# A change to a kernel

A Trainium2 kernel in raw Bass. Each change is traced through the code before it is run; then its result is given, and at the end why.

## The inputs

From the reference program:

~~~python
kernel_name = 'mk_conv_seq_d2_conv_nchw256_r4_1c3e29'
~~~

The reference program's inputs, by name, type and shape:

~~~text
x: float32 [32, 64, 16, 16]
L0_conv_gamma: float32 [64]
L0_conv_beta: float32 [64]
L1_conv_tm1_w: float32 [4, 64, 3, 3]
L1_conv_tm1_b: float32 [4]
L1_conv_tr1_w: float32 [2, 64, 3, 3]
L1_conv_tr1_b: float32 [2]
L1_conv_dcn1_w: float32 [64, 64, 3, 3]
L1_conv_bn1_g: float32 [64]
L1_conv_bn1_b: float32 [64]
L1_conv_tm2_w: float32 [4, 64, 3, 3]
L1_conv_tm2_b: float32 [4]
L1_conv_tr2_w: float32 [2, 64, 3, 3]
L1_conv_tr2_b: float32 [2]
L1_conv_dcn2_w: float32 [64, 64, 3, 3]
L1_conv_bn2_g: float32 [64]
L1_conv_bn2_b: float32 [64]
~~~

## The kernel

This version passes the check below. Parts that the changes do not touch are left out, as marked.

~~~python
from contextlib import ExitStack
from itertools import accumulate
import concourse.bass as bass
from concourse import mybir
F32 = mybir.dt.float32
F16 = mybir.dt.float16
U32 = mybir.dt.uint32
ALU = mybir.AluOpType
ACT = mybir.ActivationFunctionType
P = 128
B, C, H, W = 32, 64, 16, 16
HW = H * W
PAIRS = B // 2
TAPS = 9
HALVES = HW // P
ROWS_PER_CHUNK = P // W
PH, PW = H + 2, W + 2
OFFS = 6
TILE_COLS = 32
TAP_ROWS = 2 * OFFS
ROW_STEP = 10
TAP_ROW = [4 + k for k in range(TAPS)]
CENTRE = TAPS // 2
WC_COLS = (TAPS - 1) * TAP_ROWS + TILE_COLS
SP_TAPS = (4, 1, 7, 3)
POOL_TAPS = (0, 2, 5, 6, 8)
EPS = 1e-5
X_CHUNKS = 4
CHUNK_PAIRS = PAIRS // X_CHUNKS
GROUP = 2
JOIN_PAIRS = (1, 2, 2, 2, 2, 2, 2, 2, 1)
JOINS = [slice(sum(JOIN_PAIRS[:j]), sum(JOIN_PAIRS[:j + 1])) for j in range(len(JOIN_PAIRS))]
BLOCK_TAPS = 3
BLOCKS = TAPS // BLOCK_TAPS
ACT_TAPS = 2
ROW_CODES, COL_CODES, COARSE, REST = slice(0, 8), slice(8, 24), slice(24, 28), slice(28, 32)
FEATS = 32
BLOCK_ROWS = BLOCK_TAPS * FEATS
BLOCK_COLS = BLOCK_TAPS * C
SLOTS = 4
SLICES = HW // C
SLICE_BLOCKS = BLOCKS * SLICES
SPOTS = SLICE_BLOCKS * BLOCK_TAPS
PLACES = 4 * SPOTS
SLICE_PLACES = PLACES // SLICES
PLACE_SCALE = 32.0
ROUND_TO_EVEN_PLACE = PLACE_SCALE * 1.5 * 2.0 ** 24
ROUND_TO_QUARTER = 1.5 * 2.0 ** 21
WEIGHT_UNIT = 2.0 / PLACE_SCALE ** 2
FEAT_OPS = 15
FEAT_OP_NEEDS = {2: 1, 3: 2, 4: 2, 5: 2, 6: 3, 7: 6, 8: 5, 9: 7, 10: 5, 11: 9, 12: 8, 13: 8, 14: 11, 15: 14}
FIRST_OPS, NEXT_OPS = range(1, 8), range(8, FEAT_OPS + 1)
PIXEL_ROWS = (slice(0, 3), slice(P - 3, P))
BN_OPS = 7
CONST_SIZES = dict(ident=P, fold=P, combine=2 * SLICE_PLACES, combine_taps=SLICE_PLACES, combine_pixels=SLICE_PLACES, iota=C, edges=2)
CONST_ENDS = list(accumulate(CONST_SIZES.values()))
CONSTS = {name: (end - size, end) for (name, size), end in zip(CONST_SIZES.items(), CONST_ENDS)}
CONST_COLS = CONST_ENDS[-1]
CODES = 16
CONST16_COLS = 3 * P + CODES
def wait(eng, sem, value):
    if isinstance(value, int) and value <= 0:
        return
    eng.wait_ge(sem, value)
def for_pairs(eng, first, body):
    body(first, 0, 0)
    body(first + 1, 1, 1)
    with eng.Fori(1, PAIRS // 2 - 2) as i:
        body(2 * i + first, 0, None)
        body(2 * i + first + 1, 1, None)
    for t in range(PAIRS - 4, PAIRS):
        body(first + t, t % 2, t)
def program(nc, x, consts, consts16, conv_w, conv_b, dcn_w, vecs, out):
    x_dram = x.rearrange("(t i) c h w -> (i c) t (h w)", i=2)
    out_dram = out.rearrange("(t i) c h w -> (i c) t (h w)", i=2)
    with ExitStack() as ctx:
        def sb(name, shape, dt=F32):
            return ctx.enter_context(nc.sbuf_tensor(name, shape, dt))
        def ps(name, shape, dt=F32):
            return ctx.enter_context(nc.psum_tensor(name, shape, dt))
        def sem(name):
            return ctx.enter_context(nc.semaphore(name))
# ... lines 83 to 87 left out
        bc = sb("bc", [P, 2])
        bc_centre = sb("bc_centre", [P, 2])
        wz = sb("wz", [P, 2, HALVES, TAPS * C])
        vec = sb("vec", [P, 6])
        xflat = [sb(f"xflat{i}", [P, HW]) for i in range(2)]
        xpad = [sb(f"xpad{i}", [P, PH, PW]) for i in range(2)]
        conv_sb = sb("conv_sb", [P, HW])
        moved = sb("moved", [P, HW])
        place = sb("place", [P, SPOTS, 2, 2])
        near = sb("near", [P, SPOTS, 2, 2], F16)
        dist = sb("dist", [P, SPOTS, 2, 2])
# ... lines 99 to 106 left out
        S = sb("S", [P, 2, HALVES, BLOCK_TAPS, 2 * HW])
        Z = sb("Z", [P, 2, 2, HALVES, BLOCK_COLS])
# ... lines 109 to 136 left out
        acc_ps = ps("acc_ps", [P, 2, 512])
        side_ps = ps("side_ps", [P, 2, HW])
# ... lines 139 to 149 left out
        place_ps = side_ps[:, 1, 0:PLACES].rearrange("p (n s k) -> p n s k", s=SLICES, k=4 * BLOCK_TAPS)
        halves = (slice(0, C), slice(C, P))
# ... lines 152 to 157 left out
        pixels_in = sem("pixels_in")
        weights_in = sem("weights_in")
        cleared = sem("cleared")
# ... lines 161 to 179 left out
        pe_gate = sem("pe_gate")
        conv_done = sem("conv_done")
        conv_copied = sem("conv_copied")
        shifted_by_sp = sem("shifted_by_sp")
        shifted_by_pool = sem("shifted_by_pool")
        masked = sem("masked")
        mask_gate = sem("mask_gate")
        places_done = sem("places_done")
# ... lines 188 to 212 left out
        block = ctx.enter_context(nc.Block())
        def by_taps(T, layer):
            return T - 1 - 2 * layer
        def turned(T):
            return 16 * (T + 1)
        turned_ps = (acc_ps[:, 0, 0:2 * P], acc_ps[:, 1, 0:2 * P])
        def move_taps(eng, taps, shifted):
            for k in taps:
                by = (k // 3 - 1) * W + k % 3 - 1
                rows = slice(TAP_ROW[k], TAP_ROW[k] + (TAP_ROWS - 1) * ROW_STEP + 1, ROW_STEP)
                eng.dma_start(moved[rows, max(0, -by):HW - max(0, by)],
                              conv_sb[rows, max(0, by):HW + min(0, by)]).then_inc(shifted, 16)
        @block.sync
        def _(sp):
            for g in range(X_CHUNKS):
                chunk = slice(g * CHUNK_PAIRS, (g + 1) * CHUNK_PAIRS)
                sp.dma_start(xs[:, chunk, :], x_dram[:, chunk, :]).then_inc(x_in[g], 16)
                if g == 0:
                    sp.dma_start(ident, consts[:, 0:CONSTS["fold"][0]]).then_inc(ident_in, 16)
            sp.wait_ge(x_in[X_CHUNKS - 2], 16)
            sp.dma_start(cst[:, CONSTS["fold"][0]:CONST_COLS], consts[:, CONSTS["fold"][0]:CONST_COLS]).then_inc(consts_in, 16)
            sp.dma_start(cst16[:, :], consts16).then_inc(consts16_in, 16)
            def shift(T, layer, after_places=False):
                sp.wait_ge(masked, by_taps(T, layer))
                sp.sem_inc(turn_gate, 1)
                if after_places:
                    sp.wait_ge(places_done, T)
                move_taps(sp, SP_TAPS, shifted_by_sp)
            def turn_feats(T, parity, first_slice=0):
                sp.wait_ge(feat_step, FEAT_OPS * (T + 1))
                sp.sem_inc(turn_gate, 1)
                wait(sp, built, BLOCKS * (T - 1))
                sp.sem_inc(turn_gate, 1)
                sp.dma_start_transpose(feat_rows[:, parity, first_slice:, :],
                                       feats[:, first_slice:, :, :].rearrange("p n j f -> p (n j f)")).then_inc(feats_turned, 16)
            sp.wait_ge(cleared, 8)
            for rows in PIXEL_ROWS:
                sp.dma_start(moved[rows, :], consts[rows, CONST_COLS:CONST_COLS + HW]).then_inc(pixels_in, 16)
            for layer in range(2):
                first = PAIRS * layer
                turn_feats(first, 0, SLICES)
                shift(first + 2, layer)
                turn_feats(first + 1, 1)
                def body(T, parity, index):
                    if index is None or index < PAIRS - 3:
                        shift(T + 3, layer, index == 0)
                    if index is None or index < PAIRS - 2:
                        turn_feats(T + 2, parity)
                for t in range(PAIRS):
                    body(first + t, t % 2, t)
            for j, pairs in enumerate(JOINS):
                sp.wait_ge(rectified, j + 1)
                sp.dma_start(out_dram[:, pairs, :], raw[:, pairs, :]).then_inc(stored, 16)
            sp.wait_ge(stored, 16 * len(JOINS))
        @block.gpsimd
        def _(pool):
            pool.memset(bc[:, :], 0.0).then_inc(cleared, 1)
            pool.memset(bc_centre[:, :], 0.0).then_inc(cleared, 1)
            pool.memset(pick[:, :], 0.0).then_inc(cleared, 1)
            pool.memset(xpad[0][:, :, :], 0.0).then_inc(cleared, 1)
            pool.memset(xpad[1][:, :, :], 0.0).then_inc(cleared, 1)
            pool.memset(minus2[:, :], -2.0).then_inc(cleared, 1)
            pool.memset(moved[:, :], 0.0).then_inc(cleared, 1)
            pool.memset(feats[:, :, :, :].rearrange("p n j f -> p (n j f)"), 0.0).then_inc(cleared, 1)
            pool.wait_ge(cleared, 2)
            pool.dma_start(wc[:, :, :], conv_w).then_inc(weights_in, 16)
            for i in range(2):
                rows = slice(i * C, (i + 1) * C)
                pool.dma_start(vec[rows, :], vecs).then_inc(weights_in, 16)
                at = TAP_ROW[CENTRE] + i * OFFS * ROW_STEP
                pool.dma_start(bc_centre[at:at + (OFFS - 1) * ROW_STEP + 1:ROW_STEP, :], conv_b).then_inc(weights_in, 16)
                pool.dma_start(bc[i * OFFS:(i + 1) * OFFS, :], conv_b).then_inc(weights_in, 16)
            pool.wait_ge(x_in[X_CHUNKS - 2], 16)
            for i in range(2):
                rows = slice(i * C, (i + 1) * C)
                pool.dma_start(wz[rows, :, 0, :], dcn_w).then_inc(weights_in, 16)
            pool.wait_ge(consts_in, 16)
            pool.wait_ge(weights_in, 16 * 9)
# ... lines 291 to 293 left out
                pool.tensor_copy(by_block[:, layer, 1, :, act_cols], by_block[:, layer, 0, :, act_cols]).then_inc(wz_ready, 1)
                pool.tensor_scalar(by_block[:, layer, 1, :, dve_cols], by_block[:, layer, 0, :, dve_cols], -1.0, None,
                                   ALU.mult).then_inc(wz_ready, 1)
            def shift(T, layer, after_places=False):
                pool.wait_ge(conv_copied, T + 1)
                pool.sem_inc(mask_gate, 1)
                columns = conv_sb[:, :].rearrange("p (h w) -> p h w", w=W)[:, :, 0:W:W - 1]
                pool.tensor_tensor(columns, columns, edges.unsqueeze(1).broadcast_to([P, H, 2]), ALU.mult).then_inc(masked, 1)
                pool.wait_ge(masked, by_taps(T, layer))
                pool.sem_inc(mask_gate, 1)
                if after_places:
                    pool.wait_ge(places_done, T)
                move_taps(pool, POOL_TAPS, shifted_by_pool)
            def flatten(T, parity):
                wait(pool, padded, T + 1)
                pool.wait_ge(padded_by_dve, T // PAIRS + 1)
                wait(pool, z_done, BLOCKS * (T - 1))
                pool.sem_inc(pool_gate, 1)
                pool.tensor_copy(xflat[parity][:, :].rearrange("p (h w) -> p h w", w=W),
                                 xpad[parity][:, 1:H + 1, 1:W + 1]).then_inc(flattened, 1)
            for layer in range(2):
# ... lines 315 to 319 left out
                                           ALU.mult, ALU.add).then_inc(residual, 1)
                flatten(first, 0)
                flatten(first + 1, 1)
                shift(first + 2, layer)
                def body(T, parity, index):
                    if index == 0:
                        flatten(T + 2, parity)
                    if index < PAIRS - 3:
                        shift(T + 3, layer, index == 0)
                    if 0 < index < PAIRS - 2:
                        flatten(T + 2, parity)
                for t in range(PAIRS):
                    body(first + t, t % 2, t)
        @block.scalar
        def _(act):
            def copy_turned(j):
                act.wait_ge(xn_turned, j + 1)
                if j >= 2:
                    act.wait_ge(gram_step, j - 1)
                act.activation(xn_t[:, j % 2, :], build_ps[:, j % 2, :], ACT.Copy).then_inc(xn_t_ready, 1)
            def norm(g):
                chunk = slice(g * CHUNK_PAIRS, (g + 1) * CHUNK_PAIRS)
                act.wait_ge(stat_step, 4 * (g + 1))
                act.activation(rinv[:, chunk], sums[:, 1, chunk], ACT.Sqrt).then_inc(norms, 1)
# ... lines 344 to 355 left out
            def pad(T, parity, t, layer, lines=H):
                wait(act, conv_done, T - 1)
                wait(act, flattened, T - 1)
                inner = xpad[parity][:, 1:lines + 1, 1:W + 1]
                if layer == 0:
                    act.activation(inner, xs[:, t, 0:lines * W].rearrange("p (h w) -> p h w", w=W), ACT.Identity,
                                   bias=shift0[:, bass.ds(t, 1)], scale=scale0[:, bass.ds(t, 1)]).then_inc(padded, 1)
                else:
                    act.activation(inner, raw[:, t, 0:lines * W].rearrange("p (h w) -> p h w", w=W), ACT.Relu,
                                   bias=bshift[:, 0:1], scale=bscale[:, 0:1]).then_inc(padded, 1)
            def copy_conv(T, layer, bank):
                wait(act, conv_done, T + 1)
                wait(act, places_done, T)
                if bank == 1:
                    for n, copied in ((0, conv_half), (1, conv_copied)):
                        act.activation(conv_sb[:, n * P:(n + 1) * P], acc_ps[:, 1, n * P:(n + 1) * P], ACT.Identity,
                                       bias=bc[:, layer:layer + 1]).then_inc(copied, 1)
                    return
                act.activation(conv_sb[:, :], acc_ps[:, 0, 0:HW], ACT.Identity, bias=bc[:, layer:layer + 1]).then_inc(conv_copied, 1)
            def copy_taps(T, layer, after_shift=False):
                wait(act, conv_done, T + 1)
                if after_shift:
                    wait(act, shifted_by_sp, 16 * len(SP_TAPS) * by_taps(T - 1, layer))
                    wait(act, shifted_by_pool, 16 * len(POOL_TAPS) * by_taps(T - 1, layer))
                else:
                    wait(act, places_done, T)
                act.activation(conv_sb[:, :], side_ps[:, 0, :], ACT.Identity,
                               bias=bc_centre[:, layer:layer + 1]).then_inc(conv_copied, 1)
            def copy_Z(T, parity, b):
                wait(act, z_done, BLOCKS * T + b + 1)
                act.activation(Z[:, (parity + b) % 2, :, :, :].rearrange("p i h c -> p i (h c)"),
                               z_ps[:, :, 0:HALVES * BLOCK_COLS], ACT.Copy).then_inc(z_copied, 1)
            def rectify(T, parity, b, halves_now=(0, 1)):
                wait(act, built, BLOCKS * T + b + 1)
                for half in halves_now:
                    act.activation(S[:, (parity + b) % 2, half, 0:ACT_TAPS, :], build_ps[:, 0:ACT_TAPS, :], ACT.Relu,
                                   bias=minus2[:, :], scale=1.0 if half == 0 else -1.0).then_inc(S_by_act, 1)
            def keep_sums(T):
                wait(act, sampled, BLOCKS * (T + 1))
                wait(act, raw_ready, T)
                act.activation(lower_sums[:, :], acc_ps[:, 1, 0:HW], ACT.Copy).then_inc(lower_kept, 1)
            def rectify_first_half(T):
                wait(act, built, BLOCKS * T + 1)
                for j, ready in ((0, first_tap), (1, S_by_act)):
                    act.activation(S[:, 0, 0, j, :], build_ps[:, j, :], ACT.Relu, bias=minus2[:, :]).then_inc(ready, 1)
            for layer in range(2):
                first = PAIRS * layer
                if layer == 0:
                    act.wait_ge(norm0_ready, 1)
                    act.wait_ge(cleared, 8)
                    act.wait_ge(weights_in, 16 * 9)
                else:
                    act.wait_ge(bn_dve, 5)
# ... lines 409 to 418 left out
                act.activation(feat_rows[:, 0, 0:2, :].rearrange("p n q -> p (n q)"), turned_ps[0],
                               ACT.Copy).then_inc(rows_by_act, 1)
                rectify_first_half(first)
                copy_taps(first + 2, layer)
                rectify(first, 0, 0, (1,))
                pad(first + 3, 1, 3, layer)
                def body(T, parity, index):
                    last = index == PAIRS - 1
                    if index is None or 1 < index < PAIRS - 3:
                        pad(T + 3, 1 - parity, T + 3 - first, layer)
                    if index != 0:
                        keep_sums(T - 1)
                    if index == 1:
                        copy_taps(T + 3, layer)
                    rectify(T, parity, 1)
                    if index == 0:
                        copy_Z(T, parity, 2)
                        pad(T + 4, parity, T + 4 - first, layer)
                        copy_taps(T + 3, layer, True)
                        rectify(T, parity, 2)
                    else:
                        copy_Z(T, parity, 1)
                        if index is None or 1 < index < PAIRS - 3:
                            copy_taps(T + 3, layer)
                        rectify(T, parity, 2)
                        copy_Z(T, parity, 2)
                    if not last:
                        rectify(T + 1, 1 - parity, 0)
                        copy_Z(T + 1, 1 - parity, 0)
# ... lines 448 to 452 left out
            for j, pairs in enumerate(JOINS):
                act.wait_ge(joined, j + 1)
                act.activation(raw[:, pairs, :], raw[:, pairs, :], ACT.Relu, bias=bshift[:, 1:2]).then_inc(rectified, 1)
        @block.tensor
        def _(pe):
            pe.wait_ge(ident_in, 16)
            def keep_busy(count):
                for n in range(count):
                    pe.matmul(build_ps[:, BLOCK_TAPS - 1, 0:P], ident, ident, start=True, stop=True, skip_group_check=True)
            keep_busy(10)
            def turn(j):
                if j == PAIRS // 2 - 1:
                    pe.wait_ge(xn_by_dve, 2 * (X_CHUNKS + 1))
                else:
                    pe.wait_ge(xn_by_act if j % 2 else xn_by_dve, 2 * (j // 2 + 1))
                if j >= 2:
                    pe.wait_ge(xn_t_ready, j - 1)
# ... lines 470 to 475 left out
            def gram(j):
                pe.wait_ge(xn_t_ready, j + 1)
                for q in range(4):
                    for i in range(2):
                        at = q * P + i * C
                        slab = xn_t[:, j % 2, at:at + C]
                        mm = pe.matmul(acc_ps[i * C:(i + 1) * C, 0, 0:C], slab, slab, start=(j == 0 and q == 0),
                                       stop=(j == PAIRS // 2 - 1 and q == 3))
                mm.then_inc(gram_step, 1)
# ... lines 485 to 493 left out
            pe.wait_ge(setup_dve, 8)
            pe.transpose(side_ps[:, 1, 0:P], pick[:, :], ident).then_inc(gram_step, 1)
            pe.wait_ge(setup_dve, 9)
            pe.wait_ge(sums_ready, X_CHUNKS)
            pe.matmul(side_ps[:, 0, 0:2 * PAIRS], pick_t[:, :], sums[:, :, :].rearrange("p a t -> p (a t)"),
                      start=True, stop=True).then_inc(gram_step, 1)
            keep_busy(7)
            pe.wait_ge(weights_in, 16 * 9)
            pe.wait_ge(wz_ready, 4)
            pe.wait_ge(consts16_in, 16)
            def conv(T, parity, layer, out):
                wait(pe, padded, T + 1)
                for k in range(TAPS):
                    dy, dx = k // 3, k % 3
                    for g in range(4) if k == TAPS - 1 else (k % 4,):
                        rows = (slice(g * H // 4, (g + 1) * H // 4) if k == TAPS - 1 else slice(0, H))
                        mm = pe.matmul(out[32 * g:32 * g + 32, rows.start * W:rows.stop * W], wc[:, layer, k * TAP_ROWS:k * TAP_ROWS + TILE_COLS],
                                       xpad[parity][:, rows.start + dy:rows.stop + dy, dx:dx + W],
                                       start=(k < 4), stop=(k == TAPS - 1), skip_group_check=True)
                mm.then_inc(conv_done, 1)
            def conv_taps(T, parity, layer, places_read):
                wait(pe, padded, T + 1)
                wait(pe, feat_step, FEAT_OPS * places_read + 1)
                pe.sem_inc(pe_gate, 1)
                for i in range(2):
                    mm = pe.matmul(side_ps[halves[i], 0, :], wc[halves[i], layer, WC_COLS:WC_COLS + C],
                                   xpad[parity][halves[i], 1:H + 1, 1:W + 1], start=True, stop=True)
                mm.then_inc(conv_done, 1)
            def places_of_taps(T, layer):
                wait(pe, shifted_by_sp, 16 * len(SP_TAPS) * by_taps(T, layer))
                wait(pe, shifted_by_pool, 16 * len(POOL_TAPS) * by_taps(T, layer))
                pe.sem_inc(pe_gate, 1)
                for n in range(SLICES):
                    for i in range(2):
                        mm = pe.matmul(place_ps[halves[i], :, n, :], moved[halves[i], n * C:(n + 1) * C],
                                       combine_taps[halves[i], :], start=True, stop=True)
                mm.then_inc(places_done, 1)
            def turn_first(T):
                wait(pe, feat_step, FEAT_OPS * (T + 1))
                wait(pe, raw_ready, T)
                for n in range(SLICES):
                    mm = pe.matmul(turned_ps[n // 2][:, n % 2 * P:(n % 2 + 1) * P],
                                   feats[:, n, :, :].rearrange("p j f -> p (j f)"), ident16, start=True, stop=True)
                mm.then_inc(first_turned, 1)
            def places_of_pixels(T):
                wait(pe, feat_step, FEAT_OPS * (T - 1) + 1)
                pe.sem_inc(pe_gate, 1)
                for n in range(SLICES):
                    for i in range(2):
                        pe.matmul(place_ps[halves[i], :, n, :], moved[halves[i], n * C:(n + 1) * C],
                                  combine_pixels[halves[i], :], start=(n == 0), stop=False, skip_group_check=True)
            def places(T, conv_halves=0):
                if conv_halves:
                    wait(pe, conv_half, conv_halves)
                else:
                    wait(pe, conv_copied, T + 1)
                for n in range(SLICES):
                    if conv_halves and n == SLICES // 2:
                        wait(pe, conv_copied, T + 1)
                    for i in range(2):
                        mm = pe.matmul(place_ps[halves[i], :, n, :], conv_sb[:, n * C:(n + 1) * C],
                                       combine[:, i * SLICE_PLACES:(i + 1) * SLICE_PLACES], start=False, stop=True,
                                       skip_group_check=True)
                mm.then_inc(places_done, 1)
            def build(T, parity, b, layer, is_first=False, products=range(6)):
                if products[0] == 0:
                    if is_first and b == 0:
                        wait(pe, rows_by_act, layer + 1)
                        wait(pe, rows_by_dve, layer + 1)
                    elif b == (1 if is_first else 0):
                        wait(pe, feats_turned, turned(T))
                    wait(pe, S_by_act, HALVES * (BLOCKS * T + b))
                    wait(pe, S_by_dve, HALVES * (BLOCKS * T + b))
                    pe.sem_inc(pe_gate, 1)
                for n in products:
                    j, r, c = ((0, 0, 1), (2, 1, 0), (1, 0, 1), (1, 1, 0), (0, 0, 0), (2, 1, 1))[n]
                    mm = pe.matmul(build_ps[halves[c], j, :], masks[j % 2][halves[r], halves[c]],
                                   feat_rows[halves[r], parity, b * SLICES:(b + 1) * SLICES, :], start=True, stop=True)
                if products[-1] == 5:
                    mm.then_inc(built, 1)
            def weigh(T, parity, b, layer):
                if b == 0:
                    wait(pe, flattened, T + 1)
                wait(pe, z_copied, BLOCKS * T + b)
                pe.sem_inc(pe_gate, 1)
                for h in range(HALVES):
                    for i in range(2):
                        for c in range(2):
                            pixels = slice(h * P + c * C, h * P + (c + 1) * C)
                            mm = pe.matmul(z_ps[halves[c], i, h * BLOCK_COLS:(h + 1) * BLOCK_COLS],
                                           xflat[parity][halves[i], pixels],
                                           wz[halves[i], layer, h, b * BLOCK_COLS:(b + 1) * BLOCK_COLS], start=True, stop=True)
                mm.then_inc(z_done, 1)
            def sample(T, parity, b, products=range(6), first_taps=0):
                done = BLOCKS * T + b
                slot = (parity + b) % 2
                by_image = "p (n i q) -> p i n q"
                if b == 0:
                    wait(pe, upper_kept, T)
                    wait(pe, lower_kept, T)
                wait(pe, z_copied, done + 1)
                for n in products:
                    j, half = ((0, 0), (1, 0), (2, 0), (2, 1), (0, 1), (1, 1))[n]
                    if n == 0 and first_taps:
                        wait(pe, first_tap, first_taps)
                    elif n in (0, 4) or n == 1 and first_taps:
                        wait(pe, S_by_act, HALVES * done + half + 1)
                    elif j == ACT_TAPS:
                        wait(pe, S_by_dve, HALVES * done + half + 1)
                    if n in (0, 2, 3, 4) or n == 1 and first_taps:
                        pe.sem_inc(pe_gate, 1)
                    for g in range(2):
                        for i in range(2):
                            mm = pe.matmul(acc_ps[halves[i], g, 0:HW], Z[halves[g], slot, i, half, j * C:(j + 1) * C],
                                           S[halves[g], slot, half, j, :].rearrange(by_image, i=2, q=C)[:, i], start=(b == 0 and n == 0),
                                           stop=(b == BLOCKS - 1 and n == 5))
                if products[-1] == 5:
                    mm.then_inc(sampled, 1)
            for layer in range(2):
                first = PAIRS * layer
                if layer == 0:
                    pe.wait_ge(norm0_ready, 1)
                    pe.wait_ge(pixels_in, 16 * len(PIXEL_ROWS))
                else:
                    pe.wait_ge(bn_ready, 1)
                places_of_pixels(first)
                wait(pe, padded_by_dve, layer + 1)
                conv(first, 0, layer, acc_ps[:, 1, 0:HW])
                places(first, layer + 1)
                weigh(first, 0, 0, layer)
                conv(first + 1, 1, layer, acc_ps[:, 0, 0:HW])
                places_of_pixels(first + 1)
                places(first + 1)
                weigh(first, 0, 1, layer)
                turn_first(first)
                build(first, 0, 0, layer, True)
                conv_taps(first + 2, 0, layer, first + 1)
                def first_pair(T):
                    sample(T, 0, 0, range(4), layer + 1)
                    build(T, 0, 1, layer, True)
                    sample(T, 0, 0, range(4, 6))
                    weigh(T, 0, 2, layer)
                    conv_taps(T + 3, 1, layer, T + 1)
                    sample(T, 0, 1, range(4))
                    build(T, 0, 2, layer, True)
                    sample(T, 0, 1, range(4, 6))
                    wait(pe, conv_copied, T + 4)
                    places_of_taps(T + 2, layer)
                    sample(T, 0, 2, range(4))
                    build(T + 1, 1, 0, layer)
                    weigh(T + 1, 1, 0, layer)
                    sample(T, 0, 2, range(4, 6))
                def body(T, parity, index):
                    if index == 0:
                        first_pair(T)
                        return
                    last = index == PAIRS - 1
                    if index == 1:
                        conv_taps(T + 3, 1 - parity, layer, T + 1)
                    build(T, parity, 1, layer, products=range(4))
                    if index is None or index < PAIRS - 2:
                        places_of_taps(T + 2, layer)
                    build(T, parity, 1, layer, products=range(4, 6))
                    weigh(T, parity, 1, layer)
                    sample(T, parity, 0)
                    build(T, parity, 2, layer, products=range(4))
                    if index is None or 1 < index < PAIRS - 3:
                        conv_taps(T + 3, 1 - parity, layer, T + 2)
                    build(T, parity, 2, layer, products=range(4, 6))
                    weigh(T, parity, 2, layer)
                    sample(T, parity, 1)
                    if not last:
                        build(T + 1, 1 - parity, 0, layer)
                        weigh(T + 1, 1 - parity, 0, layer)
                    sample(T, parity, 2)
# ... lines 669 to 671 left out
                pe.wait_ge(bn_dve, BN_OPS * layer + 1)
                pe.matmul(side_ps[:, 1, 0:2], fold, bmv[:, :], start=True, stop=True).then_inc(bn_folded, 1)
                if layer == 0:
                    keep_busy(6)
        @block.vector
        def _(dve):
            def normalise(g, part):
                chunk = slice(g * CHUNK_PAIRS, (g + 1) * CHUNK_PAIRS)
                if part == 0:
                    dve.wait_ge(norms, g + 1)
                    dve.tensor_scalar(rinv[:, chunk], rinv[:, chunk], 1e-12, None, ALU.max).then_inc(rinv_step, 1)
                elif part == 1:
                    dve.wait_ge(rinv_step, 2 * g + 1)
# ... lines 685 to 710 left out
            dve.wait_ge(gram_step, PAIRS // 2)
            dve.tensor_scalar(gram_sb[:, :], acc_ps[:, 0, 0:C], 1.0 / B, None, ALU.mult).then_inc(setup_dve, 1)
            dve.wait_ge(consts_in, 16)
            dve.wait_ge(gram_step, PAIRS // 2 + 1)
            dve.tensor_copy(neg_cos[:, :], side_ps[:, 0, 0:C]).then_inc(setup_dve, 1)
            dve.wait_ge(setup_dve, 2)
            dve.scalar_tensor_tensor(out=neg_cos[:, :], in0=neg_cos[:, :], scalar=-1.0, in1=neg_cos[:, :],
                                     op0=ALU.mult, op1=ALU.min).then_inc(setup_dve, 1)
            dve.wait_ge(setup_dve, 3)
            dve.max(top8[:, :], neg_cos[:, :]).then_inc(setup_dve, 1)
            dve.wait_ge(setup_dve, 4)
            dve.max_index(top8_at[:, :], top8[:, :], neg_cos[:, :]).then_inc(setup_dve, 1)
            dve.wait_ge(setup_dve, 5)
            dve.tensor_copy(partner[:, :], top8_at[:, GROUP - 1:GROUP]).then_inc(setup_dve, 1)
            dve.wait_ge(setup_dve, 6)
            dve.wait_ge(cleared, 8)
            for i in range(2):
                rows = slice(i * C, (i + 1) * C)
                dve.tensor_scalar(pick[rows, rows], iota[rows, :], partner[rows, :], None, ALU.is_equal).then_inc(setup_dve, 1)
            dve.wait_ge(ident_in, 16)
            dve.wait_ge(gram_step, PAIRS // 2 + 2)
            dve.tensor_tensor(pick_t[:, :], side_ps[:, 1, 0:P], ident, ALU.add).then_inc(setup_dve, 1)
            dve.wait_ge(gram_step, PAIRS // 2 + 3)
            dve.tensor_scalar(gmean[:, 0, :], side_ps[:, 0, 0:PAIRS], -HW / 2.0 / (GROUP * HW), None, ALU.mult)
# ... lines 735 to 744 left out
            dve.wait_ge(weights_in, 16 * 9)
            dve.tensor_scalar(scale0[:, :], gstd[:, :], vec[:, 0:1], None, ALU.mult).then_inc(setup_dve, 1)
            dve.tensor_tensor(shift0[:, :], gmean[:, 0, :], gstd[:, :], ALU.mult).then_inc(setup_dve, 1)
            dve.wait_ge(setup_dve, 15)
            dve.tensor_scalar(shift0[:, :], shift0[:, :], vec[:, 0:1], vec[:, 1:2], ALU.mult, ALU.add).then_inc(norm0_ready, 1)
            def features(T, ops, layer, conv_ahead=False):
                done = FEAT_OPS * T
                in_line = "p t a e -> p (t a e)"
                by_axis = "p t a e -> p (t a) e"
                by_slot = "p (m j) f -> p m j f"
                for op in ops:
# ... lines 756 to 809 left out
                    ins.then_inc(feat_step, 1)
            def rectify(T, parity, b):
                wait(dve, built, BLOCKS * T + b + 1)
                slot = (parity + b) % 2
                dve.tensor_scalar(S[:, slot, 0, ACT_TAPS, :], build_ps[:, ACT_TAPS, :], -2.0, 0.0,
                                  ALU.add, ALU.max).then_inc(S_by_dve, 1)
                dve.tensor_scalar(S[:, slot, 1, ACT_TAPS, :], build_ps[:, ACT_TAPS, :], 2.0, 0.0,
                                  ALU.add, ALU.min).then_inc(S_by_dve, 1)
            def keep_sums(T, t):
                wait(dve, sampled, BLOCKS * (T + 1))
                dve.tensor_copy(raw[:, t, :], acc_ps[:, 0, 0:HW]).then_inc(upper_kept, 1)
                wait(dve, upper_kept, T + 1)
                wait(dve, lower_kept, T + 1)
                dve.tensor_tensor(raw[:, t, :], raw[:, t, :], lower_sums[:, :], ALU.add).then_inc(raw_ready, 1)
            def statistics(T, t):
                wait(dve, raw_ready, T + 1)
                dve.bn_stats(bstats[:, t, :], raw[:, t, :]).then_inc(stats_ready, 1)
            dve.wait_ge(consts16_in, 16)
            dve.wait_ge(cleared, 8)
            for layer in range(2):
                first = PAIRS * layer
                lower = xpad[0][:, 1 + H // 2:H + 1, 1:W + 1]
                lines = slice(HW // 2, HW)
                if layer == 0:
                    dve.wait_ge(norm0_ready, 1)
                    dve.wait_ge(cleared, 8)
                    dve.tensor_scalar(lower, xs[:, 0, lines].rearrange("p (h w) -> p h w", w=W), scale0[:, 0:1],
                                      shift0[:, 0:1], ALU.mult, ALU.add).then_inc(padded_by_dve, 1)
                else:
# ... lines 839 to 843 left out
                    dve.wait_ge(scaled, 1)
                    dve.tensor_scalar(lower, lower, 0.0, None, ALU.max).then_inc(padded_by_dve, 1)
                features(first, range(1, FEAT_OPS + 1), layer)
                features(first + 1, range(1, 2), layer)
# ... lines 848 to 851 left out
                features(first + 1, range(4, FEAT_OPS + 1), layer)
                def body(T, parity, index):
                    last = index == PAIRS - 1
                    has_second = index is None or index < PAIRS - 2
                    if index != 0:
                        keep_sums(T - 1, T - 1 - first)
                    rectify(T, parity, 1)
                    if index == 0:
                        rectify(T, parity, 2)
                        features(T + 2, FIRST_OPS, layer, True)
                        rectify(T + 1, 1 - parity, 0)
                        features(T + 2, NEXT_OPS, layer)
                        return
                    statistics(T - 1, T - 1 - first)
                    if has_second:
                        features(T + 2, FIRST_OPS, layer, index == 1)
                    rectify(T, parity, 2)
                    if has_second:
                        features(T + 2, NEXT_OPS, layer)
                    if not last:
                        rectify(T + 1, 1 - parity, 0)
# ... lines 873 to 904 left out
    def put(name, a):
        c[:, CONSTS[name][0]:CONSTS[name][1]] = a
    put("ident", np.eye(P))
    put("fold", part[:, None] % C == part[None, :] % C)
    taps = np.arange(TAPS).reshape(BLOCKS, BLOCK_TAPS, 1)
# ... lines 910 to 931 left out
    for rows in PIXEL_ROWS:
# ... lines 933 to 961 left out
def kernel(**inputs):
# ... lines 963 to 966 left out
    consts, consts16 = shape_constants()
# ... lines 968 to 982 left out
    for name, v in (("x", a["x"]), ("consts", consts), ("consts16", consts16), ("conv_w", conv_w), ("conv_b", conv_b),
# ... lines 984 to 986 left out
        args.append(nc.dram_tensor(f"in_{name}", v.shape, mybir.dt.from_np(v.dtype), kind="ExternalInput").ap())
    args.append(nc.dram_tensor("out_0", (B, C, H, W), F32, kind="ExternalOutput").ap())
# ... lines 989 to 991 left out
~~~

## The check

Each version is built for the chip and then run in the instruction-level simulator with its race detector on. The run must end, and the outputs must be finite and agree with the reference within bounds. A version can fail by a data race, a semaphore race, a deadlock, NaN or inf, wrong values, a read of memory that it has not written, or a refusal by the build. The simulator fills memory that was never written with NaN and refuses most reads of bytes that still belong to an earlier tile. The race detector takes semaphore waits and drains, with what follows from them, as order. Queue order serves between TensorE's matmuls and transposes, except in the row-tile case below; on another engine it does not order a compute instruction's write after an earlier compute instruction's read, whatever the distance. It also counts as data races, when nothing orders them, two engines on one PSUM bank and 32-partition quadrant, reads included; two matmuls from different row tiles of one tiling mode into one bank and quadrant; and two Pool instructions in which different Q7 cores both read or both write the same 16 partitions, the cores being counted from each operand's start partition. A wait on an engine's compute instruction covers its earlier compute instructions. Most reads of SBUF or PSUM bytes last written under another tensor's name are refused, padding included.

## Change 1, to the kernel above

~~~diff
--- before.py
+++ after.py
@@ -91,8 +91,8 @@
         vec = sb("vec", [P, 6])
         xflat = [sb(f"xflat{i}", [P, HW]) for i in range(2)]
         xpad = [sb(f"xpad{i}", [P, PH, PW]) for i in range(2)]
-        conv_sb = sb("conv_sb", [P, HW])
-        moved = sb("moved", [P, HW])
+        conv_sb = [sb(f"conv_sb{i}", [P, HW]) for i in range(2)]
+        moved = [sb(f"moved{i}", [P, HW]) for i in range(2)]
         place = sb("place", [P, SPOTS, 2, 2])
         near = sb("near", [P, SPOTS, 2, 2], F16)
         dist = sb("dist", [P, SPOTS, 2, 2])
@@ -180,8 +180,8 @@
         pe_gate = sem("pe_gate")
         conv_done = sem("conv_done")
         conv_copied = sem("conv_copied")
-        shifted_by_sp = sem("shifted_by_sp")
-        shifted_by_pool = sem("shifted_by_pool")
+        shifted_by_sp = [sem(f"shifted_by_sp{i}") for i in range(2)]
+        shifted_by_pool = [sem(f"shifted_by_pool{i}") for i in range(2)]
         masked = sem("masked")
         mask_gate = sem("mask_gate")
         places_done = sem("places_done")
@@ -213,15 +213,17 @@
         block = ctx.enter_context(nc.Block())
         def by_taps(T, layer):
             return T - 1 - 2 * layer
+        def shifts(T, parity, layer, taps):
+            return 8 * len(taps) * (T - parity - 2 * layer)
         def turned(T):
             return 16 * (T + 1)
         turned_ps = (acc_ps[:, 0, 0:2 * P], acc_ps[:, 1, 0:2 * P])
-        def move_taps(eng, taps, shifted):
+        def move_taps(eng, parity, taps, shifted):
             for k in taps:
                 by = (k // 3 - 1) * W + k % 3 - 1
                 rows = slice(TAP_ROW[k], TAP_ROW[k] + (TAP_ROWS - 1) * ROW_STEP + 1, ROW_STEP)
-                eng.dma_start(moved[rows, max(0, -by):HW - max(0, by)],
-                              conv_sb[rows, max(0, by):HW + min(0, by)]).then_inc(shifted, 16)
+                eng.dma_start(moved[parity][rows, max(0, -by):HW - max(0, by)],
+                              conv_sb[parity][rows, max(0, by):HW + min(0, by)]).then_inc(shifted[parity], 16)
         @block.sync
         def _(sp):
             for g in range(X_CHUNKS):
@@ -232,12 +234,10 @@
             sp.wait_ge(x_in[X_CHUNKS - 2], 16)
             sp.dma_start(cst[:, CONSTS["fold"][0]:CONST_COLS], consts[:, CONSTS["fold"][0]:CONST_COLS]).then_inc(consts_in, 16)
             sp.dma_start(cst16[:, :], consts16).then_inc(consts16_in, 16)
-            def shift(T, layer, after_places=False):
+            def shift(T, parity, layer):
                 sp.wait_ge(masked, by_taps(T, layer))
                 sp.sem_inc(turn_gate, 1)
-                if after_places:
-                    sp.wait_ge(places_done, T)
-                move_taps(sp, SP_TAPS, shifted_by_sp)
+                move_taps(sp, parity, SP_TAPS, shifted_by_sp)
             def turn_feats(T, parity, first_slice=0):
                 sp.wait_ge(feat_step, FEAT_OPS * (T + 1))
                 sp.sem_inc(turn_gate, 1)
@@ -245,17 +245,18 @@
                 sp.sem_inc(turn_gate, 1)
                 sp.dma_start_transpose(feat_rows[:, parity, first_slice:, :],
                                        feats[:, first_slice:, :, :].rearrange("p n j f -> p (n j f)")).then_inc(feats_turned, 16)
-            sp.wait_ge(cleared, 8)
-            for rows in PIXEL_ROWS:
-                sp.dma_start(moved[rows, :], consts[rows, CONST_COLS:CONST_COLS + HW]).then_inc(pixels_in, 16)
+            sp.wait_ge(cleared, 9)
+            for i in range(2):
+                for rows in PIXEL_ROWS:
+                    sp.dma_start(moved[i][rows, :], consts[rows, CONST_COLS:CONST_COLS + HW]).then_inc(pixels_in, 16)
             for layer in range(2):
                 first = PAIRS * layer
                 turn_feats(first, 0, SLICES)
-                shift(first + 2, layer)
+                shift(first + 2, 0, layer)
                 turn_feats(first + 1, 1)
                 def body(T, parity, index):
                     if index is None or index < PAIRS - 3:
-                        shift(T + 3, layer, index == 0)
+                        shift(T + 3, 1 - parity, layer)
                     if index is None or index < PAIRS - 2:
                         turn_feats(T + 2, parity)
                 for t in range(PAIRS):
@@ -272,7 +273,8 @@
             pool.memset(xpad[0][:, :, :], 0.0).then_inc(cleared, 1)
             pool.memset(xpad[1][:, :, :], 0.0).then_inc(cleared, 1)
             pool.memset(minus2[:, :], -2.0).then_inc(cleared, 1)
-            pool.memset(moved[:, :], 0.0).then_inc(cleared, 1)
+            pool.memset(moved[0][:, :], 0.0).then_inc(cleared, 1)
+            pool.memset(moved[1][:, :], 0.0).then_inc(cleared, 1)
             pool.memset(feats[:, :, :, :].rearrange("p n j f -> p (n j f)"), 0.0).then_inc(cleared, 1)
             pool.wait_ge(cleared, 2)
             pool.dma_start(wc[:, :, :], conv_w).then_inc(weights_in, 16)
@@ -294,16 +296,14 @@
                 pool.tensor_copy(by_block[:, layer, 1, :, act_cols], by_block[:, layer, 0, :, act_cols]).then_inc(wz_ready, 1)
                 pool.tensor_scalar(by_block[:, layer, 1, :, dve_cols], by_block[:, layer, 0, :, dve_cols], -1.0, None,
                                    ALU.mult).then_inc(wz_ready, 1)
-            def shift(T, layer, after_places=False):
+            def shift(T, parity, layer):
                 pool.wait_ge(conv_copied, T + 1)
                 pool.sem_inc(mask_gate, 1)
-                columns = conv_sb[:, :].rearrange("p (h w) -> p h w", w=W)[:, :, 0:W:W - 1]
+                columns = conv_sb[parity][:, :].rearrange("p (h w) -> p h w", w=W)[:, :, 0:W:W - 1]
                 pool.tensor_tensor(columns, columns, edges.unsqueeze(1).broadcast_to([P, H, 2]), ALU.mult).then_inc(masked, 1)
                 pool.wait_ge(masked, by_taps(T, layer))
                 pool.sem_inc(mask_gate, 1)
-                if after_places:
-                    pool.wait_ge(places_done, T)
-                move_taps(pool, POOL_TAPS, shifted_by_pool)
+                move_taps(pool, parity, POOL_TAPS, shifted_by_pool)
             def flatten(T, parity):
                 wait(pool, padded, T + 1)
                 pool.wait_ge(padded_by_dve, T // PAIRS + 1)
@@ -320,12 +320,12 @@
                                            ALU.mult, ALU.add).then_inc(residual, 1)
                 flatten(first, 0)
                 flatten(first + 1, 1)
-                shift(first + 2, layer)
+                shift(first + 2, 0, layer)
                 def body(T, parity, index):
                     if index == 0:
                         flatten(T + 2, parity)
                     if index < PAIRS - 3:
-                        shift(T + 3, layer, index == 0)
+                        shift(T + 3, 1 - parity, layer)
                     if 0 < index < PAIRS - 2:
                         flatten(T + 2, parity)
                 for t in range(PAIRS):
@@ -365,21 +365,18 @@
                                    bias=bshift[:, 0:1], scale=bscale[:, 0:1]).then_inc(padded, 1)
             def copy_conv(T, layer, bank):
                 wait(act, conv_done, T + 1)
-                wait(act, places_done, T)
+                wait(act, places_done, T - 1)
+                into = conv_sb[1 - bank]
                 if bank == 1:
                     for n, copied in ((0, conv_half), (1, conv_copied)):
-                        act.activation(conv_sb[:, n * P:(n + 1) * P], acc_ps[:, 1, n * P:(n + 1) * P], ACT.Identity,
+                        act.activation(into[:, n * P:(n + 1) * P], acc_ps[:, 1, n * P:(n + 1) * P], ACT.Identity,
                                        bias=bc[:, layer:layer + 1]).then_inc(copied, 1)
                     return
-                act.activation(conv_sb[:, :], acc_ps[:, 0, 0:HW], ACT.Identity, bias=bc[:, layer:layer + 1]).then_inc(conv_copied, 1)
-            def copy_taps(T, layer, after_shift=False):
+                act.activation(into[:, :], acc_ps[:, 0, 0:HW], ACT.Identity, bias=bc[:, layer:layer + 1]).then_inc(conv_copied, 1)
+            def copy_taps(T, parity, layer):
                 wait(act, conv_done, T + 1)
-                if after_shift:
-                    wait(act, shifted_by_sp, 16 * len(SP_TAPS) * by_taps(T - 1, layer))
-                    wait(act, shifted_by_pool, 16 * len(POOL_TAPS) * by_taps(T - 1, layer))
-                else:
-                    wait(act, places_done, T)
-                act.activation(conv_sb[:, :], side_ps[:, 0, :], ACT.Identity,
+                wait(act, places_done, T - 1)
+                act.activation(conv_sb[parity][:, :], side_ps[:, 0, :], ACT.Identity,
                                bias=bc_centre[:, layer:layer + 1]).then_inc(conv_copied, 1)
             def copy_Z(T, parity, b):
                 wait(act, z_done, BLOCKS * T + b + 1)
@@ -402,7 +399,7 @@
                 first = PAIRS * layer
                 if layer == 0:
                     act.wait_ge(norm0_ready, 1)
-                    act.wait_ge(cleared, 8)
+                    act.wait_ge(cleared, 9)
                     act.wait_ge(weights_in, 16 * 9)
                 else:
                     act.wait_ge(bn_dve, 5)
@@ -419,7 +416,7 @@
                 act.activation(feat_rows[:, 0, 0:2, :].rearrange("p n q -> p (n q)"), turned_ps[0],
                                ACT.Copy).then_inc(rows_by_act, 1)
                 rectify_first_half(first)
-                copy_taps(first + 2, layer)
+                copy_taps(first + 2, 0, layer)
                 rectify(first, 0, 0, (1,))
                 pad(first + 3, 1, 3, layer)
                 def body(T, parity, index):
@@ -429,17 +426,17 @@
                     if index != 0:
                         keep_sums(T - 1)
                     if index == 1:
-                        copy_taps(T + 3, layer)
+                        copy_taps(T + 3, 1 - parity, layer)
                     rectify(T, parity, 1)
                     if index == 0:
+                        copy_taps(T + 3, 1 - parity, layer)
                         copy_Z(T, parity, 2)
+                        rectify(T, parity, 2)
                         pad(T + 4, parity, T + 4 - first, layer)
-                        copy_taps(T + 3, layer, True)
-                        rectify(T, parity, 2)
                     else:
                         copy_Z(T, parity, 1)
                         if index is None or 1 < index < PAIRS - 3:
-                            copy_taps(T + 3, layer)
+                            copy_taps(T + 3, 1 - parity, layer)
                         rectify(T, parity, 2)
                         copy_Z(T, parity, 2)
                     if not last:
@@ -519,13 +516,13 @@
                     mm = pe.matmul(side_ps[halves[i], 0, :], wc[halves[i], layer, WC_COLS:WC_COLS + C],
                                    xpad[parity][halves[i], 1:H + 1, 1:W + 1], start=True, stop=True)
                 mm.then_inc(conv_done, 1)
-            def places_of_taps(T, layer):
-                wait(pe, shifted_by_sp, 16 * len(SP_TAPS) * by_taps(T, layer))
-                wait(pe, shifted_by_pool, 16 * len(POOL_TAPS) * by_taps(T, layer))
+            def places_of_taps(T, parity, layer):
+                wait(pe, shifted_by_sp[parity], shifts(T, parity, layer, SP_TAPS))
+                wait(pe, shifted_by_pool[parity], shifts(T, parity, layer, POOL_TAPS))
                 pe.sem_inc(pe_gate, 1)
                 for n in range(SLICES):
                     for i in range(2):
-                        mm = pe.matmul(place_ps[halves[i], :, n, :], moved[halves[i], n * C:(n + 1) * C],
+                        mm = pe.matmul(place_ps[halves[i], :, n, :], moved[parity][halves[i], n * C:(n + 1) * C],
                                        combine_taps[halves[i], :], start=True, stop=True)
                 mm.then_inc(places_done, 1)
             def turn_first(T):
@@ -535,14 +532,14 @@
                     mm = pe.matmul(turned_ps[n // 2][:, n % 2 * P:(n % 2 + 1) * P],
                                    feats[:, n, :, :].rearrange("p j f -> p (j f)"), ident16, start=True, stop=True)
                 mm.then_inc(first_turned, 1)
-            def places_of_pixels(T):
+            def places_of_pixels(T, parity):
                 wait(pe, feat_step, FEAT_OPS * (T - 1) + 1)
                 pe.sem_inc(pe_gate, 1)
                 for n in range(SLICES):
                     for i in range(2):
-                        pe.matmul(place_ps[halves[i], :, n, :], moved[halves[i], n * C:(n + 1) * C],
+                        pe.matmul(place_ps[halves[i], :, n, :], moved[parity][halves[i], n * C:(n + 1) * C],
                                   combine_pixels[halves[i], :], start=(n == 0), stop=False, skip_group_check=True)
-            def places(T, conv_halves=0):
+            def places(T, parity, conv_halves=0):
                 if conv_halves:
                     wait(pe, conv_half, conv_halves)
                 else:
@@ -551,7 +548,7 @@
                     if conv_halves and n == SLICES // 2:
                         wait(pe, conv_copied, T + 1)
                     for i in range(2):
-                        mm = pe.matmul(place_ps[halves[i], :, n, :], conv_sb[:, n * C:(n + 1) * C],
+                        mm = pe.matmul(place_ps[halves[i], :, n, :], conv_sb[parity][:, n * C:(n + 1) * C],
                                        combine[:, i * SLICE_PLACES:(i + 1) * SLICE_PLACES], start=False, stop=True,
                                        skip_group_check=True)
                 mm.then_inc(places_done, 1)
@@ -613,17 +610,17 @@
                 first = PAIRS * layer
                 if layer == 0:
                     pe.wait_ge(norm0_ready, 1)
-                    pe.wait_ge(pixels_in, 16 * len(PIXEL_ROWS))
+                    pe.wait_ge(pixels_in, 2 * 16 * len(PIXEL_ROWS))
                 else:
                     pe.wait_ge(bn_ready, 1)
-                places_of_pixels(first)
+                places_of_pixels(first, 0)
                 wait(pe, padded_by_dve, layer + 1)
                 conv(first, 0, layer, acc_ps[:, 1, 0:HW])
-                places(first, layer + 1)
+                places(first, 0, layer + 1)
                 weigh(first, 0, 0, layer)
                 conv(first + 1, 1, layer, acc_ps[:, 0, 0:HW])
-                places_of_pixels(first + 1)
-                places(first + 1)
+                places_of_pixels(first + 1, 1)
+                places(first + 1, 1)
                 weigh(first, 0, 1, layer)
                 turn_first(first)
                 build(first, 0, 0, layer, True)
@@ -638,11 +635,11 @@
                     build(T, 0, 2, layer, True)
                     sample(T, 0, 1, range(4, 6))
                     wait(pe, conv_copied, T + 4)
-                    places_of_taps(T + 2, layer)
-                    sample(T, 0, 2, range(4))
+                    places_of_taps(T + 2, 0, layer)
+                    sample(T, 0, 2, range(2))
                     build(T + 1, 1, 0, layer)
                     weigh(T + 1, 1, 0, layer)
-                    sample(T, 0, 2, range(4, 6))
+                    sample(T, 0, 2, range(2, 6))
                 def body(T, parity, index):
                     if index == 0:
                         first_pair(T)
@@ -652,7 +649,7 @@
                         conv_taps(T + 3, 1 - parity, layer, T + 1)
                     build(T, parity, 1, layer, products=range(4))
                     if index is None or index < PAIRS - 2:
-                        places_of_taps(T + 2, layer)
+                        places_of_taps(T + 2, parity, layer)
                     build(T, parity, 1, layer, products=range(4, 6))
                     weigh(T, parity, 1, layer)
                     sample(T, parity, 0)
@@ -723,7 +720,7 @@
             dve.wait_ge(setup_dve, 5)
             dve.tensor_copy(partner[:, :], top8_at[:, GROUP - 1:GROUP]).then_inc(setup_dve, 1)
             dve.wait_ge(setup_dve, 6)
-            dve.wait_ge(cleared, 8)
+            dve.wait_ge(cleared, 9)
             for i in range(2):
                 rows = slice(i * C, (i + 1) * C)
                 dve.tensor_scalar(pick[rows, rows], iota[rows, :], partner[rows, :], None, ALU.is_equal).then_inc(setup_dve, 1)
@@ -825,14 +822,14 @@
                 wait(dve, raw_ready, T + 1)
                 dve.bn_stats(bstats[:, t, :], raw[:, t, :]).then_inc(stats_ready, 1)
             dve.wait_ge(consts16_in, 16)
-            dve.wait_ge(cleared, 8)
+            dve.wait_ge(cleared, 9)
             for layer in range(2):
                 first = PAIRS * layer
                 lower = xpad[0][:, 1 + H // 2:H + 1, 1:W + 1]
                 lines = slice(HW // 2, HW)
                 if layer == 0:
                     dve.wait_ge(norm0_ready, 1)
-                    dve.wait_ge(cleared, 8)
+                    dve.wait_ge(cleared, 9)
                     dve.tensor_scalar(lower, xs[:, 0, lines].rearrange("p (h w) -> p h w", w=W), scale0[:, 0:1],
                                       shift0[:, 0:1], ALU.mult, ALU.add).then_inc(padded_by_dve, 1)
                 else:
~~~

### Trace

1. The diff in order.
- `conv_sb`, `moved`: two SBUF tensors each, [128, 256] fp32, 2 KiB more per partition in all.
- `shifted_by_sp`, `shifted_by_pool`: two semaphores each.
- New `shifts()`; `move_taps` takes a parity.
- SP and Pool `shift`: parity added, `after_places` and its `places_done` wait removed.
- SP: `cleared` 9, four pixel DMAs.
- Pool: one more memset.
- ACT `copy_conv`, `copy_taps`: `places_done` T becomes T - 1; shifted waits removed; index 0 order changed.
- PE: parity operands, `pixels_in` 64, `shifts()` waits, `first_pair` splits `sample(T, 0, 2)` at 2 instead of 4.
- DVE: `cleared` 9.

2. Counts. Memsets: bc, bc_centre, pick, xpad0, xpad1, minus2, moved0, moved1, feats, which is 9. Pixel DMAs: 2 x 2 x 16 = 64, matching `2 * 16 * len(PIXEL_ROWS)`. Both close.

3. `shifts` for SP (4 taps). T=2, parity 0: 8*4*2 = 64, one shift of four DMAs. T=3, parity 1: 8*4*(3-1) = 64. T=14: 448 = 7 shifts. T=18, layer 1: 8*4*(18-2) = 512 = 8 shifts, and layer 0 gave parity 0 the seven T = 2..14. T=19, parity 1: 8*4*(19-1-2) = 512, after seven at T = 3..15. Pool uses 5 taps with the same form. The values agree.

4. Can increments of two shifts mix on one semaphore? Shift T+2 needs `masked`, hence `conv_copied` T+3, hence the ACT copy after `places_done` T+1, whose matmuls follow the PE wait for shift T's full count. No mixing, so no partial completion can pass a wait.

5. Is SBUF reuse safe? `copy_taps(T)` writes conv_sb[T%2] after `places_done` T-1, meaning places of T-2 are finished; PE had waited for the T-2 DMAs that read conv_sb. moved[T%2] is overwritten after the same chain. For T=2, `places_done` 1 covers `places_of_pixels(0, 0)` and `places(0, 0, ...)`. `copy_conv(16)` with bank 1 writes conv_sb[0] after `places_done` 15, T=14. `copy_conv(17)` writes conv_sb[1] after 16, T=15. SBUF closes.

6. Never-written reads: moved[1] is memset whole, then gets pixel rows 0-2 and 125-127; tap rows run from 4 to 12+110 = 122. `places_of_pixels(first + 1, 1)` follows `pixels_in` 64. Written under its own name.

7. The old `places_done` wait in `copy_taps` also did something for PSUM. `side_ps` is [128, 2, 256] fp32: 2048 bytes, one bank. `copy_taps` reads `side_ps[:, 0, :]`; `places_of_taps` writes `place_ps`, which is `side_ps[:, 1, ...]`. The Trainium skill's PSUM page makes any pair of engines on one bank and quadrant a collision, even at disjoint columns. So every copy must be ordered against every places write.

8. Index 0, T=0. PE runs `conv_taps(3)`, later `wait(pe, conv_copied, T + 4)` = 4, then `places_of_taps(2, ...)`. ACT's copy_taps(3) is the fourth `conv_copied`. Ordered by that wait.

9. Middle trip, T=5. PE: `places_of_taps(7)`, then sample b0, then conv_taps(8) after `feat_step` 15*7+1, then build, weigh, sample b1, build(6, b0), sample b2, build(6, b1), `places_of_taps(8)`. ACT does copy_taps(8) before `rectify(5, parity, 2)`; PE's build(6, b0) waits `S_by_act` 2*18 = 36, which includes that rectify. So the copy precedes places(8).

10. Index 1, T=1. PE's lines are `conv_taps(T + 3, 1 - parity, layer, T + 1)`, `build(T, parity, 1, layer, products=range(4))`, `places_of_taps(T + 2, parity, layer)`. ACT's are keep_sums(0), `copy_taps(T + 3, 1 - parity, layer)`, then rectify(1, b1). copy_taps(4) waits `conv_done` 5 and now `places_done` 3. Before the change it waited `places_done` 4, which is places_of_taps(3) itself, so copy followed write.

11. Does anything on PE hold places_of_taps(3) until the copy ends? Build(1, b1) waits `feats_turned` 32, `S_by_act` 2*4 = 8 and `S_by_dve` 8. The eighth `S_by_act` is from rectify(1, b0), issued at the end of ACT's index 0 and before copy_taps(4). b is 1 and not first, so there is no z wait. places_of_taps(3) waits `shifted_by_sp[1]` 64 and `shifted_by_pool[1]` 80, both from shift(3), which depends on `conv_copied` 4, not 5. `pe_gate` is only incremented here. No line makes PE see `conv_copied` 5.

12. Conversely, does ACT see the places? `places_done` 3 is places_of_taps(2). keep_sums(0) waits `sampled` 3, earlier on PE; `conv_done` 5 is before the build. So ACT's read of `side_ps[:, 0, :]` on all 128 partitions and PE's writes to `side_ps[:, 1, ...]` in both halves are unordered, and close in time: only four products of build lie between. Layer 1 repeats it at T=17. PE waits on no `feat_step` between conv_taps(4) and places_of_taps(3); its wait of 31 in conv_taps comes before that conv.

13. Could a deadlock come first? ACT index 0: copy_taps(3) needs conv_taps(3), which needs padded 4 (prologue) and weigh b2 before it, needing `z_copied` 2; copies of b0 and b1 must come from the left-out ACT prologue. copy_Z(0, b2) needs `z_done` 3; rectify(0, b2) needs `built` 3, after sample b1. PE's early build(1, b0) needs `S_by_act` 6 from that rectify, which does not wait on it. pad(4) needs `flattened` 3, and Pool flattens 2 after `z_done` 3. No cycle shows.

14. Early build(1, b0) overwrites build_ps after both engines have rectified b2; weigh(1, b0) waits `z_copied` 3; S slot 1 and Z slot 1 were last read by sample b1, already issued ahead on PE before `built` 4 and `z_done` 4. Closed.

15. The forecast rests on steps 10 to 12: the loosened `places_done` wait leaves an ACT read and TensorE writes on one PSUM bank with no order at index 1. The detector should report it on any schedule, since no semaphore chain exists. SBUF, counts and progress appear sound, so this is expected as the first failure.

Verdict before the run: it fails with a data race (chance of passing: 4 in 100).

### Result

The version failed with a data race.

~~~text
PsumBankConflict: PSUM bank conflict (core 0): Activation READ(side_ps) and the earlier PE WRITE(side_ps) both use PSUM bank 7, partitions 0-31, and nothing orders them: the earlier instruction is PE instruction #335 and engine Activation is only synchronized with PE instructions through #324.
Prior Instruction I-1923 :  PE Matmult out=[dt.float32@side_ps_set+292:[[512, 64], [48, 3], [1, 12]]] in=[dt.float32@cst_set+328:[[466, 64], [1, 36]], dt.float32@moved1_set+192:[[256, 64], [1, 64]]] start_tensor_calc=True stop_tensor_calc=True tile_size=(64, 64) tile_position=(0, 0) 
Current Instruction I-989 : ACT Activation wait:S[places_done]>=3 out=[dt.float32@conv_sb0_set:[[256, 128], [1, 256]]] in=[dt.float32@side_ps_set:[[512, 128], [1, 256]], dt.float32@bc_centre_set:[[2, 128], [1, 1]], 1, 0] func=ActivationFunctionType.Identity  update:S[conv_copied]++1
~~~

## Trying a fix

Steps 10 to 12 found it: `places_done` >= 3 synchronizes Activation only through PE #324, while PE #335 writes `side_ps` from `moved1`, `places_of_taps(3)`. PE must wait for `conv_copied` 5 first, as `first_pair` does for 4; restoring `places_done` T would undo the loosened wait.

~~~diff
--- before.py
+++ after.py
@@ -650,4 +650,6 @@
                     build(T, parity, 1, layer, products=range(4))
                     if index is None or index < PAIRS - 2:
+                        if index == 1:
+                            wait(pe, conv_copied, T + 4)
                         places_of_taps(T + 2, parity, layer)
                     build(T, parity, 1, layer, products=range(4, 6))
~~~

At T = 1 and 17 the wait asks for 5 and 21, reached by the copies of 4 and 20, so the bank is read before PE writes it. Those copies need only earlier PE work, `conv_done` 5 and `places_done` 3, so no cycle shows. The left-out `conv_ahead` lines likely order DVE's reads; if they do not, the new `places_done` chain does. A hidden second fault remains the main risk. Chance of passing: 88 in 100.

The patched version passed the check.

The pass shows that the added wait cures the missing order in both layers without restoring the ACT wait; the patched version was not run on a chip. It ends the overlap of `copy_taps(4)` with `places_of_taps(3)`, and its layer 1 repeat, which the shared bank forbids. #324 is credited wrongly: the matmul eleven before #335 ends `conv_taps(4)`, so `conv_done` 5 reaches it. "`conv_done` 5 and `places_done` 3" fit T = 1; T = 17 needs 21 and 19. The `conv_ahead` remark and its `places_done` fallback guess at left-out lines.

## Why change 1 failed

The rule is that two engines on one PSUM bank and quadrant need an order even at disjoint columns; it stands in the Trainium skill's PSUM page and in the check. Before the change, the ACT wait for T put the copy after the places call. `T - 1` fits the doubled SBUF buffers but drops that PSUM order. On a chip, accesses that overlap in time would raise `PSUM_COLLISION` and mostly return wrong reads (not run).

The trace in hindsight. The forecast was right, and steps 10 to 12 decided it. These two statements are false. Step 11: "Build(1, b1) waits `feats_turned` 32". The branch is `elif b == (1 if is_first else 0)`, so without `is_first` only b = 0 waits there; build(1, b1) waits only `S_by_act` 8 and `S_by_dve` 8. The finding stands without it. Its "b is 1 and not first, so there is no z wait" gives a wrong reason: `build` has no z wait for any b. Step 13 puts `built` 3 "after sample b1", but `first_pair` issues only `sample(T, 0, 1, range(4))` before `build(T, 0, 2, layer, True)`; the last two products follow it. No finding depends on either. Step 13 rested partly on the left-out ACT prologue. The failing run settles the missing order at layer 0. The repeat at T=17 was not reported by itself; the patched version orders both places and passes.

To carry over. When a buffer is doubled and a semaphore wait loosened to match, list every other memory that the wait ordered, above all two engines' accesses, reads included, to one PSUM bank and quadrant, whatever the columns, and recheck the irregular first trips of the loop.
